# A change to a kernel

A Trainium2 kernel in Tile for eight cores. Each change is traced through the code before it is run; then its result is given, and at the end why.

## The inputs

From the reference program:

~~~python
kernel_name = 'mk_xattn_ffn_d1_seqx_r2_ea7b79'
~~~

The reference program's inputs, by name, type and shape, before any split over the cores:

~~~text
x: bfloat16 [32, 100, 512]
ctx_1024: bfloat16 [32, 722, 512]
L0_xattn_ln_g: bfloat16 [512]
L0_xattn_ln_b: bfloat16 [512]
L0_xattn_w_in: bfloat16 [1024, 512]
L0_xattn_wp_w1: bfloat16 [128, 256]
L0_xattn_wp_b1: bfloat16 [128]
L0_xattn_wp_ln_g: bfloat16 [128]
L0_xattn_wp_ln_b: bfloat16 [128]
L0_xattn_wp_w2: bfloat16 [3, 128]
L0_xattn_wp_b2: bfloat16 [3]
L0_xattn_w_out: bfloat16 [512, 1024]
L0_xattn_b_out: bfloat16 [512]
L0_ffn_W: bfloat16 [8, 512, 512]
L0_ffn_b: bfloat16 [8, 512]
L0_ffn_logits: bfloat16 [8]
L0_ffn_u: bfloat16 [8]
~~~

## The kernel

This version passes the check below.

~~~python
from contextlib import ExitStack
import concourse.bass as bass
import concourse.tile as tile
from concourse import mybir
from concourse.masks import make_identity
BF = mybir.dt.bfloat16
F32 = mybir.dt.float32
U32 = mybir.dt.uint32
AF = mybir.ActivationFunctionType
ALU = mybir.AluOpType
AX = mybir.AxisListType
NB, NQ, NM, D, H, HD = 4, 100, 722, 512, 8, 128
NT = 6
NQ_ALL, NM_ALL = 32 * NQ, 32 * NM
GROUPS = [list(range(8))]
EPS = 1e-5
def input_shard_spec():
    dim0 = (("core_a", "core_b", "hbm"), None, None)
    return {"x": dim0, "ctx_1024": dim0}
def kernel(tc, ins, outs):
    nc = tc.nc
    V, A, G, PE, SP = nc.vector, nc.scalar, nc.gpsimd, nc.tensor, nc.sync
    out = outs[0]
    rows = [min(128, NM - t * 128) for t in range(NT)]
    A.preload_act_table_set("natural_log_exp_and_others")
    with ExitStack() as st:
        cp = st.enter_context(tc.sbuf_pool(name="const", bufs=1))
        sm = st.enter_context(tc.sbuf_pool(name="small", bufs=4))
        kk = st.enter_context(tc.sbuf_pool(name="kk", bufs=2))
        c3 = st.enter_context(tc.sbuf_pool(name="ctxp", bufs=3))
        early = ExitStack()
        ep = early.enter_context(tc.sbuf_pool(name="early", bufs=1))
        wk = early.enter_context(tc.sbuf_pool(name="earlyw", bufs=2))
        kp = st.enter_context(tc.psum_pool(name="kp", bufs=3))
        tp = st.enter_context(tc.psum_pool(name="tp", bufs=2))
        mp = st.enter_context(tc.psum_pool(name="mp", bufs=3))
        st.enter_context(tc.manual_schedule(engines={mybir.EngineType.PE, mybir.EngineType.Pool, mybir.EngineType.DVE, mybir.EngineType.Activation}))
        xt = cp.tile([NQ + 1, NB, D], BF, name="xt")
        gb8 = cp.tile([8, 128], BF, name="gb8")
        ctx = [c3.tile([128, NT, D], BF, name=f"ctx{b}", tag="ctx") for b in range(NB)]
        win = ep.tile([128, H, D], BF, name="win")
        cin = ins["ctx_1024"]
        def load_ctx(b, lo, hi):
            t1 = min(hi, 5)
            SP.dma_start(
                out=ctx[b][:, lo:t1, :],
                in_=cin[b, lo * 128:t1 * 128, :].rearrange("(t p) d -> p t d", p=128),
            )
            if hi == 6:
                SP.dma_start(out=ctx[b][:rows[5], 5, :], in_=cin[b, 640:NM, :])
        wv = ins["L0_xattn_w_in"].rearrange("(h p) d -> p h d", p=128)
        A.dma_start(out=gb8[0:4, :], in_=ins["L0_xattn_ln_g"].rearrange("(k p) -> k p", p=128))
        A.dma_start(out=gb8[4:8, :], in_=ins["L0_xattn_ln_b"].rearrange("(k p) -> k p", p=128))
        load_ctx(0, 0, 3)
        SP.dma_start(out=win[:, 0:4, :], in_=wv[:, 0:4, :])
        SP.dma_start(out=win[:, 4:8, :], in_=wv[:, 4:8, :])
        load_ctx(0, 3, 6)
        SP.dma_start(out=xt[:NQ], in_=ins["x"].rearrange("b n d -> n b d"))
        uu = cp.tile([1, 8], BF, name="uu")
        lg = cp.tile([1, 8], BF, name="lg")
        A.dma_start(out=uu[:], in_=ins["L0_ffn_u"][:].unsqueeze(0))
        A.dma_start(out=lg[:], in_=ins["L0_ffn_logits"][:].unsqueeze(0))
        load_ctx(1, 0, 6)
        load_ctx(2, 0, 6)
        for b in range(NB):
            SP.dma_start(out=xt[NQ:NQ + 1, b, :], in_=ins["L0_xattn_b_out"][:].unsqueeze(0))
        w1n = cp.tile([128, 2, HD], BF, name="w1n")
        SP.dma_start(out=w1n[:], in_=ins["L0_xattn_wp_w1"].rearrange("j (c d) -> j c d", c=2))
        vecs = {}
        for nm, key in (("b1", "L0_xattn_wp_b1"), ("lng", "L0_xattn_wp_ln_g"), ("lnb", "L0_xattn_wp_ln_b")):
            vecs[nm] = cp.tile([8, HD], BF, name=nm)
            SP.dma_start(out=vecs[nm][:], in_=ins[key][:].partition_broadcast(8))
        w2 = cp.tile([8, 3, HD], BF, name="w2")
        SP.dma_start(out=w2[:], in_=ins["L0_xattn_wp_w2"][:, :].partition_broadcast(8))
        b2 = cp.tile([8, 3], BF, name="b2")
        SP.dma_start(out=b2[:], in_=ins["L0_xattn_wp_b2"][:].partition_broadcast(8))
        load_ctx(3, 0, 6)
        ident = cp.tile([128, 128], BF, name="ident")
        make_identity(nc, ident[:])
        epsc = cp.tile([128, 1], F32, name="epsc")
        G.memset(epsc[:], EPS)
        pay = cp.tile([128, 12], F32, name="pay")
        G.memset(pay[:], 0.0)
        ones8 = cp.tile([8, 128], F32, name="ones8")
        G.memset(ones8[:], 1.0)
        idx1 = cp.tile([128, NQ], BF, name="idx1")
        G.affine_select(out=idx1[:], in_=ident[:, :NQ], compare_op=ALU.not_equal, fill=1.0, base=-NQ,
                        pattern=[[0, NQ]], channel_multiplier=1)
        row1 = cp.tile([128, NQ], BF, name="row1")
        G.memset(row1[:], 0.0)
        G.memset(row1[0:1, :], 1.0)
        fb = cp.tile([128, D], BF, name="fb")
        G.memset(fb[:], 0.0)
        Rd = cp.tile([128, NB, H, NQ], BF, name="Rd")
        G.memset(Rd[:], 0.0)
        sT = [cp.tile([128, 128], BF, name=f"sT{i}") for i in range(4)]
        for i in range(4):
            G.memset(sT[i][:], 0.0)
        identf = cp.tile([128, 128], F32, name="identf")
        V.tensor_copy(identf[:], ident[:])
        offd = cp.tile([128, 128], F32, name="offd")
        V.tensor_scalar(offd[:], ident[:], -1.0, 1.0, ALU.mult, ALU.add)
        gbc = cp.tile([128, 8], F32, name="gbc")
        WT = cp.tile([128, 4, H * HD], BF, name="WT")
        cT = [cp.tile([128, 4, NM], BF, name=f"cT{b}", tag="cT", bufs=3) for b in range(NB)]
        cacc = cp.tile([128, 4, NB, 2], F32, name="cacc")
        QT = cp.tile([128, H, NB, NQ], BF, name="QT")
        qr = cp.tile([8, NB, NQ], BF, name="qr")
        Mb = [cp.tile([128, H, HD + 2], BF, name=f"Mb{b}") for b in range(NB)]
        woT = cp.tile([128, H, D], BF, name="woT")
        w1T = cp.tile([128, 2, HD], BF, name="w1T")
        wf = cp.tile([128, 4, D], BF, name="wf")
        cf = cp.tile([128, 8], F32, name="cf")
        prv = cp.tile([96, 132], F32, name="prv")
        sel = cp.tile([96, 8, 12], F32, name="sel")
        G.memset(sel[:], 0.0)
        G.affine_select(out=sel[:], in_=sel[:], compare_op=ALU.not_equal, fill=1.0, base=0,
                        pattern=[[-12, 8], [-1, 12]], channel_multiplier=1)
        sel12 = cp.tile([96, 12], F32, name="sel12")
        V.tensor_reduce(sel12[:], sel[:].rearrange("p r c -> p c r"), AX.X, ALU.add)
        xq = ep.tile([NQ, NB, D], BF, name="xq")
        xqT = ep.tile([128, 4, NB * NQ], BF, name="xqT")
        qc = ep.tile([NQ, NB, H, HD], BF, name="qc")
        cs = ep.tile([128, H, HD], BF, name="cs")
        crv = ep.tile([128, 8, HD], BF, name="crv")
        mvc = [cp.tile([128, NT, 2], F32, name=f"mvc{b}") for b in range(NB)]
        for b in range(NB):
            G.memset(mvc[b][:], 1.0)
        S = {}
        def one(shape, nm, dt=F32):
            return sm.tile(shape, dt, name=nm, bufs=1)
        def rs_act(r, v, P=128):
            A.activation(r, v, AF.Ln, bias=epsc[:P])
            A.activation(r, r, AF.Exp, scale=-0.5)
        def hs_1(key, bn, P, n, E):
            n2, t1, t2 = (one([128, n], f"{nm}{key}")[:P] for nm in ("hn", "ht", "hr"))
            mean, m2 = bn[:, :, 1], bn[:, :, 2]
            E.tensor_tensor(n2, mean, mean, ALU.mult)
            E.tensor_scalar(t1, m2, 1.0 / HD, None, ALU.mult)
            E.tensor_scalar(t2, m2, 2.0 / 127.0, 2.0, ALU.mult, ALU.min)
            E.tensor_tensor(n2, n2, t1, ALU.add)
            S["hs", key] = n2, t1, t2, m2
        def hs_act(key):
            n2, t1, _, m2 = S["hs", key]
            A.activation(n2, n2, AF.Ln, scale=float(HD))
            A.activation(t1, m2, AF.Ln, scale=1.0 / 127.0, bias=1.0)
            A.activation(n2, n2, AF.Exp, scale=-0.5)
            A.activation(t1, t1, AF.Exp, scale=-1.0)
        def hs_2(key, E, out):
            _, t1, t2, _ = S["hs", key]
            E.tensor_tensor(out, t2, t1, ALU.mult)
        def gb_stage():
            gbp = tp.tile([128, 8], BF, name="gbp", tag="tr")
            PE.transpose(gbp[:], gb8[:], ident[0:8, 0:8])
            V.tensor_copy(gbc[:], gbp[:])
        def w_stage(hf, k0, ev):
            ps = tp.tile([128, 2, 512], BF, name="wtp", tag="tr")
            for k in (k0, k0 + 1):
                for h in range(4):
                    PE.transpose(ps[:, k - k0, h * HD:(h + 1) * HD], win[:, hf * 4 + h, k * 128:(k + 1) * 128], ident[:])
            ev(WT[:, k0:k0 + 2, hf * 512:(hf + 1) * 512], ps[:])
        def ln_s(*tiles):
            bns = []
            for b, t in tiles:
                S["mv", b] = mvc[b]
                bns.append(sm.tile([128, 6], F32, name="bnc"))
                V.bn_stats(bns[-1][:rows[t]], ctx[b][:rows[t], t, :])
            for (b, t), bn in zip(tiles, bns):
                V.bn_aggr(mvc[b][:rows[t], t, :], bn[:rows[t]])
        def ln_r(b, g):
            r = one([128, 3], f"rc{b}{g}")
            rs_act(r[:], S["mv", b][:, 3 * g:3 * g + 3, 1])
            S["r", b, g] = r
        def ln_n(b, g, engines):
            r = S["r", b, g]
            nm = one([128, 3], f"nmc{b}{g}")
            V.scalar_tensor_tensor(nm[:], S["mv", b][:, 3 * g:3 * g + 3, 0], -1.0, r[:], ALU.mult, ALU.mult)
            for j in range(3):
                t = 3 * g + j
                p = rows[t]
                c = ctx[b][:p, t, :]
                if engines[j] is A:
                    A.activation(c, c, AF.Identity, bias=nm[:p, j:j + 1], scale=r[:p, j:j + 1])
                else:
                    engines[j].tensor_scalar(c, c, r[:p, j:j + 1], nm[:p, j:j + 1], ALU.mult, ALU.add)
        def c_T(b, g, ks=(0, 2)):
            ts = range(3 * g, 3 * g + 3)
            n = sum(rows[t] for t in ts)
            for k0 in ks:
                ps = tp.tile([128, 2, 384], BF, name="ctp", tag="tr")
                for k in (k0, k0 + 1):
                    for t in ts:
                        p, j = rows[t], t - 3 * g
                        PE.transpose(ps[:, k - k0, j * 128:j * 128 + p], ctx[b][:p, t, k * 128:(k + 1) * 128], ident[:p, :p])
                for k in (k0, k0 + 1):
                    A.activation(cT[b][:, k, g * 384:g * 384 + n], ps[:, k - k0, :n], AF.Identity,
                                 bias=gbc[:, 4 + k:5 + k], scale=gbc[:, k:k + 1], accum_out=cacc[:, k, b, g:g + 1])
        def x_1():
            mv = one([NQ, NB, 2], "mvx")
            bns = [sm.tile([NQ, 6], F32, name="bnx") for b in range(NB)]
            for b in range(NB):
                V.bn_stats(bns[b][:], xt[:NQ, b, :])
            for b in range(NB):
                V.bn_aggr(mv[:, b, :], bns[b][:])
            S["mvx"] = mv
        def x_2():
            r1 = one([NQ, NB], "r1")
            rs_act(r1[:], S["mvx"][:, :, 1], NQ)
            vv = one([NQ, NB], "vv")
            V.tensor_tensor(vv[:], r1[:], r1[:], ALU.mult)
            V.tensor_tensor(vv[:], vv[:], S["mvx"][:, :, 1], ALU.mult)
            S["r1"], S["vv"] = r1, vv
        def x_3():
            r2 = one([NQ, NB], "r2")
            rs_act(r2[:], S["vv"][:], NQ)
            V.tensor_tensor(r2[:], r2[:], S["r1"][:], ALU.mult)
            nmx = one([NQ, NB], "nmx")
            V.scalar_tensor_tensor(nmx[:], S["mvx"][:, :, 0], -1.0, r2[:], ALU.mult, ALU.mult)
            for b in range(NB):
                V.tensor_scalar(xq[:, b, :], xt[:NQ, b, :], r2[:, b:b + 1], nmx[:, b:b + 1], ALU.mult, ALU.add)
        def x_T():
            for k in range(4):
                ps = tp.tile([128, NB * NQ], BF, name="xtp", tag="tr")
                for b in range(NB):
                    PE.transpose(ps[:, b * NQ:(b + 1) * NQ], xq[:, b, k * 128:(k + 1) * 128], ident[:NQ, :NQ])
                A.activation(xqT[:, k, :], ps[:], AF.Identity, bias=gbc[:, 4 + k:5 + k], scale=gbc[:, k:k + 1],
                             accum_out=pay[:, k:k + 1])
        def proj(lhs, p, dst, bn, now, between=None):
            for hf in range(2):
                if hf and between:
                    between()
                ps = kp.tile([128, 512], F32, name="kps", tag="kps")
                for k in range(4):
                    PE.matmul(ps[:p], lhs[:, k, :], WT[:, k, hf * 512:(hf + 1) * 512], start=k == 0, stop=k == 3)
                A.copy(dst[:, hf * 4:hf * 4 + 4, :], ps[:p].rearrange("p (h d) -> p h d", h=4))
                if now:
                    f_stats(dst, bn, hf * 4, hf * 4 + 4)
        def f_stats(dst, bn, lo=0, hi=H):
            for h in range(lo, hi, 2):
                V.bn_stats(bn[:, h:h + 2, :].rearrange("p h s -> p (h s)"), dst[:, h:h + 2, :].rearrange("p h d -> p d h"))
        def q_proj(b):
            qb = wk.tile([NQ, H, HD], BF, name="qb", bufs=4)
            bn = wk.tile([NQ, H, 3], F32, name="bnq", bufs=4)
            proj(xqT[:, :, b * NQ:(b + 1) * NQ], NQ, qb[:], bn[:], False)
            S["q", b] = qb, bn
        def q_stats(b):
            qb, bn = S["q", b]
            f_stats(qb, bn)
            hs_1(f"q{b}", bn[:], NQ, H, G)
        def q_cen(b):
            qb, bn = S["q", b]
            G.tensor_tensor(qc[:, b], qb[:], bn[:, :, 1:2].to_broadcast([NQ, H, HD]), ALU.subtract)
        def q_hat(b):
            qb, _ = S["q", b]
            r = S["hs", f"q{b}"][0]
            qh = wk.tile([NQ, H, HD], BF, name="qh")
            V.tensor_tensor(qh[:], qb[:], r.unsqueeze(2).to_broadcast([NQ, H, HD]), ALU.mult)
            rb = wk.tile([NQ, H], BF, name="qrb")
            hs_2(f"q{b}", G, rb[:])
            S["qh", b] = qh, rb
        def q_tr(b):
            qh, rb = S["qh", b]
            ps = tp.tile([128, 9 * NQ], BF, name="qtp", tag="tr")
            for h in range(H):
                PE.transpose(ps[:, h * NQ:(h + 1) * NQ], qh[:, h, :], ident[:NQ, :NQ])
            PE.transpose(ps[:8, H * NQ:], rb[:], ident[:NQ, :NQ])
            A.copy(QT[:, :, b, :], ps[:, :H * NQ].rearrange("p (h n) -> p h n", h=H))
            V.tensor_copy(qr[:, b, :], ps[:8, H * NQ:])
        def q_diag():
            for h in range(H):
                SP.dma_start(out=Rd[h:h + 1, :, h, :], in_=qr[h:h + 1])
        def corr(hf):
            ps = mp.tile([128, 4, HD], F32, name="csp", tag="mps")
            for j in range(4):
                h = hf * 4 + j
                for b in range(NB):
                    PE.matmul(ps[:, j, :], qc[:, b, h, :], qc[:, b, h, :], start=b == 0, stop=b == NB - 1)
            A.copy(cs[:, hf * 4:hf * 4 + 4, :], ps[:])
        def corr_swap():
            with tc.collective(replica_groups=GROUPS, shared_outs=[crv[:]], sems=1) as cc:
                inc = cc.remote_dma_broadcast_einops(crv[:], cs[:], remote_sem=cc.sems[0], rearrange="R p S f -> S p R f")
                cc.wait_inc(cc.sems[0], inc, acquire=[crv[:]])
        def corr_score():
            cr = one([128, HD], "cr")
            V.tensor_reduce(cr[:], crv[:].rearrange("p r f -> p f r"), AX.X, ALU.add)
            V.tensor_tensor(cr[:], cr[:], offd[:], ALU.mult)
            junk = one([128, HD], "crj")
            V.scalar_tensor_tensor(junk[:], cr[:], 1.0, cr[:], ALU.mult, ALU.mult, accum_out=pay[:, 8:9])
        def pay_sums():
            V.tensor_reduce(pay[:, 4:8], cacc[:].rearrange("p k b g -> p k (b g)"), AX.X, ALU.add)
        def share_sums():
            pay_sums()
            ps = mp.tile([12, 128], F32, name="ptp", tag="mps")
            PE.transpose(ps[:], pay[:], identf[:])
            payT = one([12, 132], "payT")
            G.memset(payT[:], 0.0)
            A.activation(payT[:, 0:128], ps[:], AF.Copy, accum_out=payT[:, 128:129])
            with tc.collective(replica_groups=GROUPS, shared_outs=[prv[:]], sems=1) as cc:
                inc = cc.remote_dma_broadcast_einops(prv[:], payT[:], remote_sem=cc.sems[0], repeat="R c p -> S (R c) p")
                cc.wait_inc(cc.sems[0], inc, acquire=[prv[:]])
        def k_tile(b, t, between=None):
            if t == 0:
                Kb = kk.tile([128, NT, H, HD], BF, name="Kb")
                Kh = kk.tile([128, NT, H, HD + 2], BF, name="Kh")
                bn = kk.tile([128, NT, H, 3], F32, name="bnk")
                V.memset(bn[:, NT - 1], 1.0)
                S["k", b] = Kb, Kh, bn
            Kb, Kh, bn = S["k", b]
            p = rows[t]
            proj(cT[b][:, :, t * 128:t * 128 + p], p, Kb[:p, t], bn[:p, t], 6 * b + t > 20, between)
        def k_stats(b, t):
            Kb, _, bn = S["k", b]
            f_stats(Kb[:rows[t], t], bn[:rows[t], t])
        def k_hs(b, lo, hi, E=None):
            bn = S["k", b][2]
            key = f"k{b}{lo}"
            hs_1(key, bn[:, lo:hi].rearrange("p t h s -> p (t h) s"), 128, (hi - lo) * H, E or G)
            for u in range(lo, hi):
                S["kg", b, u] = key, u - lo
        def k_ratio(b, lo, hi, E=None):
            hs_2(f"k{b}{lo}", E or G, S["k", b][1][:, lo:hi, :, HD].rearrange("p t h -> p (t h)"))
        def k_hat(b, t, E=None):
            E = E or G
            Kb, Kh, _ = S["k", b]
            key, j = S["kg", b, t]
            r = S["hs", key][0]
            p = rows[t]
            E.tensor_tensor(Kh[:p, t, :, 0:HD], Kb[:p, t], r[:p, j * H:(j + 1) * H].unsqueeze(2).to_broadcast([p, H, HD]), ALU.mult)
        def m_stage(b, i):
            Kb, Kh, _ = S["k", b]
            h0 = 3 * i
            n = min(3, H - h0)
            ps = mp.tile([128, 3, HD + 1], F32, name="mps", tag="mps")
            for j in range(n):
                for t in range(NT):
                    p = rows[t]
                    PE.matmul(ps[:, j, :], Kb[:p, t, h0 + j, :], Kh[:p, t, h0 + j, 0:HD + 1], start=t == 0, stop=t == NT - 1)
            A.copy(Mb[b][:, h0:h0 + n, 0:HD + 1], ps[:, :n, :])
        mlast = []
        def m_last(lo, hi):
            b = NB - 1
            Kb, Kh, _ = S["k", b]
            if lo == 0:
                for i in range(3):
                    mlast.append(mp.tile([128, 3, HD + 1], F32, name="mpl", tag="mps"))
            for h in range(H):
                for t in range(lo, hi):
                    p = rows[t]
                    PE.matmul(mlast[h // 3][:, h % 3, :], Kb[:p, t, h, :], Kh[:p, t, h, 0:HD + 1],
                              start=t == 0 and h % 3 == 0, stop=t == NT - 1 and h in (2, 5, 7))
            if hi == NT:
                for i in range(3):
                    n = min(3, H - 3 * i)
                    ev = V.tensor_copy if i == 1 else A.copy
                    ev(Mb[b][:, 3 * i:3 * i + n, 0:HD + 1], mlast[i][:, :n, :])
        def ffn_1():
            gm = one([1, 8], "gm")
            A.activation(gm[:], uu[:], AF.Ln)
            V.tensor_scalar(gm[:], gm[:], -1.0, 1e-18, ALU.mult, ALU.max)
            S["gm"] = gm
        def ffn_2():
            gm = S["gm"]
            A.activation(gm[:], gm[:], AF.Ln)
            V.scalar_tensor_tensor(gm[:], gm[:], -1.0, lg[:], ALU.mult, ALU.add)
            mx = one([1, 8], "mx")
            V.max(mx[:], gm[:])
            mi = one([1, 8], "mi", U32)
            V.max_index(mi[:], mx[:], gm[:])
            idx = SP.value_load(mi[0:1, 0:1], min_val=0, max_val=7)
            SP.dma_start(out=wf[:], in_=ins["L0_ffn_W"][bass.ds(idx, 1), :, :].rearrange("o (k p) e -> p (o k) e", p=128))
            SP.dma_start(out=fb[0:1, :], in_=ins["L0_ffn_b"][bass.ds(idx, 1), :])
        won = []
        def load_won(i):
            w = c3.tile([128, NT, D], BF, name=f"won{i}", tag="ctx")
            won.append(w[:, 0:4, :])
            SP.dma_start(out=w[:, 0:4, :], in_=ins["L0_xattn_w_out"].rearrange("(c p) e -> p c e", p=128)[:, :, i * D:(i + 1) * D])
        def wo_stage(h):
            ps = tp.tile([128, 2, D], BF, name="wop", tag="tr")
            for j in range(2):
                for c in range(4):
                    PE.transpose(ps[:, j, c * 128:(c + 1) * 128], won[h // 4][:, c, (h % 4 + j) * 128:(h % 4 + j + 1) * 128], ident[:])
            A.copy(woT[:, h:h + 2, :], ps[:])
        def w1_stage():
            ps = tp.tile([128, 2, HD], BF, name="w1p", tag="tr")
            for c in range(2):
                PE.transpose(ps[:, c, :], w1n[:, c, :], ident[:])
            V.tensor_copy(w1T[:], ps[:])
        def co_1():
            ps = mp.tile([128, 12], F32, name="gsp", tag="mps")
            PE.matmul(ps[:], prv[:, 0:128], sel12[:], start=True, stop=True)
            gs = one([128, 8], "gs")
            V.tensor_scalar(gs[:, 0:4], ps[:, 0:4], 1.0 / NQ_ALL, None, ALU.mult)
            V.tensor_scalar(gs[:, 4:8], ps[:, 4:8], 1.0 / NM_ALL, None, ALU.mult)
            ghl = one([128, 2, 8], "ghl", BF)
            V.tensor_copy(ghl[:, 0, :], gs[:])
            V.tensor_tensor(ghl[:, 1, :], gs[:], ghl[:, 0, :], ALU.subtract)
            S["g"] = ghl
        def co_2():
            gv = S["g"][:].rearrange("p i (s k) -> p k i s", s=2)
            ps = mp.tile([128, H, 2, 2], F32, name="gps", tag="mps")
            for h in range(H):
                for k in range(4):
                    PE.matmul(ps[:, h], WT[:, k, h * HD:(h + 1) * HD], gv[:, k], start=k == 0, stop=k == 3)
            fsb = one([128, H, 2, 2], "fsb")
            V.tensor_copy(fsb[:], ps[:])
            ft = one([128, 2, H], "ft")
            V.tensor_tensor(ft[:].rearrange("p s h -> p h s"), fsb[:, :, 0, :], fsb[:, :, 1, :], ALU.add)
            fhl = one([128, 2, 2, H], "fhl", BF)
            V.tensor_copy(fhl[:, 0], ft[:])
            V.tensor_tensor(fhl[:, 1], ft[:], fhl[:, 0], ALU.subtract)
            S["f"] = fhl
            ps = mp.tile([8, 1], F32, name="dps", tag="mps")
            PE.matmul(ps[:], sel[:, :, 8], prv[:, 128:129], start=True, stop=True)
            dc = one([8, 1], "dc")
            V.tensor_scalar(dc[:], ps[:], 2.0 ** -60, None, ALU.max)
            S["dc"] = dc
        def co_3():
            fhl, dc = S["f"], S["dc"]
            A.activation(dc[:], dc[:], AF.Ln)
            A.activation(dc[:], dc[:], AF.Exp, scale=0.5)
            A.activation(dc[:], dc[:], AF.Exp, scale=-5.0 / (NQ_ALL * HD * HD))
            ps = mp.tile([128, HD], F32, name="h1p", tag="mps")
            n = 0
            for i in range(2):
                for s in range(2):
                    PE.matmul(ps[:H, :], fhl[:, i, s, :], w1T[:, s, :], start=n == 0, stop=n == 3)
                    n += 1
            h1 = one([8, HD], "h1")
            V.tensor_tensor(h1[:], ps[:H, :], vecs["b1"][:], ALU.add)
            bn = one([8, 6], "bn8")
            mv = one([8, 2], "mv8")
            V.bn_stats(bn[:], h1[:])
            V.bn_aggr(mv[:], bn[:])
            S["h1"], S["mv8"] = h1, mv
        def co_4():
            h1, mv = S["h1"], S["mv8"]
            r8 = one([8, 1], "r8")
            rs_act(r8[:], mv[:, 1:2], 8)
            V.tensor_scalar(h1[:], h1[:], mv[:, 0:1], r8[:], ALU.subtract, ALU.mult)
            V.tensor_tensor(h1[:], h1[:], vecs["lng"][:], ALU.mult)
            V.tensor_tensor(h1[:], h1[:], vecs["lnb"][:], ALU.add)
            V.tensor_scalar(h1[:], h1[:], 0.0, None, ALU.max)
            lo = one([8, 3, HD], "lo")
            V.tensor_tensor(lo[:], w2[:], h1[:].unsqueeze(1).to_broadcast([8, 3, HD]), ALU.mult)
            l3 = one([8, 3], "l3")
            V.tensor_reduce(l3[:], lo[:], AX.X, ALU.add)
            V.tensor_tensor(l3[:], l3[:], b2[:], ALU.add)
            m3 = one([8, 1], "m3")
            V.tensor_reduce(m3[:], l3[:], AX.X, ALU.max)
            V.tensor_scalar(l3[:], l3[:], m3[:], None, ALU.subtract)
            S["l3"] = l3
        def co_5():
            l3 = S["l3"]
            s3 = one([8, 1], "s3")
            A.activation(l3[:], l3[:], AF.Exp, accum_out=s3[:])
            V.reciprocal(s3[:], s3[:])
            V.tensor_scalar(l3[:], l3[:], s3[:], None, ALU.mult)
            ca = one([8, 1], "ca")
            V.scalar_tensor_tensor(ca[:], l3[:, 1:2], S["dc"][:], l3[:, 0:1], ALU.mult, ALU.add)
            dg = one([8, 8], "dg")
            V.tensor_scalar(dg[:], identf[:8, :8], ca[:], None, ALU.mult)
            S["dg"], S["ww"] = dg, l3[:, 2:3]
        def co_6():
            ps = mp.tile([128, 8], F32, name="cfp", tag="mps")
            PE.matmul(ps[:], ones8[:], S["dg"][:], start=True, stop=True)
            V.tensor_copy(cf[:], ps[:])
            for h in range(H):
                if h % 2:
                    A.activation(QT[:, h], QT[:, h], AF.Copy, scale=cf[:, h:h + 1])
                else:
                    V.tensor_scalar(QT[:, h], QT[:, h], cf[:, h:h + 1], None, ALU.mult)
        def o_s(b):
            ps = tp.tile([8, 128], BF, name="stp", tag="tr")
            PE.transpose(ps[:], Mb[b][:, :, HD], ident[:])
            V.tensor_scalar(sT[b][:8], ps[:], S["ww"], None, ALU.mult)
        def o_mix(b):
            oT = lp.tile([128, H, NQ], BF, name="oT")
            for hf in range(2):
                ps = tp.tile([128, 4, NQ], F32, name="ops", tag="tr")
                for j in range(4):
                    h = hf * 4 + j
                    PE.matmul(ps[:, j, :], Mb[b][:, h, 0:HD], QT[:, h, b, :], start=True, stop=False)
                    PE.matmul(ps[:, j, :], sT[b][:], Rd[:, b, h, :], start=False, stop=True)
                ev = V.tensor_copy if hf else A.copy
                ev(oT[:, hf * 4:hf * 4 + 4, :], ps[:])
            S["oT", b] = oT
        def o_x(b):
            ps = kp.tile([128, D], F32, name="yps", tag="kps")
            PE.matmul(ps[:NQ], idx1[:NQ + 1], xt[:, b, :], start=True, stop=False)
            S["y", b] = ps
        def o_proj(b):
            oT, ps = S["oT", b], S["y", b]
            for h in range(H):
                PE.matmul(ps[:NQ], oT[:, h, :], woT[:, h, :], start=False, stop=h == H - 1)
            bn = sm.tile([NQ, 6], F32, name="bnf")
            mv = sm.tile([NQ, 2], F32, name="mvf")
            V.bn_stats(bn[:], ps[:NQ])
            V.bn_aggr(mv[:], bn[:])
            r = sm.tile([NQ, 1], F32, name="rf")
            rs_act(r[:], mv[:, 1:2], NQ)
            x1 = lp.tile([NQ, D], F32, name="x1")
            A.copy(x1[:], ps[:NQ])
            xh = lp.tile([NQ, D], BF, name="xh")
            V.tensor_scalar(xh[:], ps[:NQ], mv[:, 0:1], r[:], ALU.subtract, ALU.mult)
            S["xh", b], S["x1", b] = xh, x1
        def o_T(b):
            xh = S["xh", b]
            ps = tp.tile([128, 4, NQ], BF, name="ftp", tag="tr")
            for k in range(4):
                PE.transpose(ps[:, k, :], xh[:, k * 128:(k + 1) * 128], ident[:NQ, :NQ])
            fT = lp.tile([128, 4, NQ], BF, name="fT")
            A.copy(fT[:], ps[:])
            S["fT", b] = fT
        def o_ffn(b, cc):
            fT, x1 = S["fT", b], S["x1", b]
            ps = kp.tile([128, D], F32, name="fps", tag="kps")
            PE.matmul(ps[:NQ], row1[:], fb[:], start=True, stop=False)
            for k in range(4):
                PE.matmul(ps[:NQ], fT[:, k, :], wf[:, k, :], start=False, stop=k == 3)
            fin = lp.tile([NQ, D], BF, name="fin")
            V.tensor_tensor(fin[:], ps[:NQ], x1[:], ALU.add)
            inc = cc.remote_dma_broadcast_einops(every[b][:], fin[:], remote_sem=cc.sems[b], repeat="R p f -> S p R f")
            cc.wait_inc(cc.sems[b], inc, acquire=[every[b][:]])
            SP.dma_start(out=out.rearrange("(r b) p f -> b p r f", b=NB)[b], in_=every[b][:])
        def open_late():
            early.close()
            p = st.enter_context(tc.sbuf_pool(name="late", bufs=2, reuse_waits="tile"))
            return p, [p.tile([NQ, 8, D], BF, name=f"every{b}", tag="every", bufs=NB) for b in range(NB)]
        gb_stage()
        w_stage(0, 0, A.copy)
        w_stage(0, 2, A.copy)
        ln_s((0, 0), (0, 1), (0, 2))
        ln_r(0, 0)
        ln_n(0, 0, (A, V, G))
        w_stage(1, 0, V.tensor_copy)
        w_stage(1, 2, V.tensor_copy)
        c_T(0, 0)
        ln_s((0, 3), (0, 4), (0, 5))
        ln_r(0, 1)
        ln_n(0, 1, (V, G, G))
        ln_at = {2: [6], 3: [7, 8], 4: [9, 10], 5: [11], 6: [12, 13], 7: [14, 15], 8: [16, 17], 9: [18, 19], 10: [20, 21],
                 11: [22, 23]}
        steps = {}
        def at(n, f, *a):
            steps.setdefault(n, []).append((f, a))
        def run(n):
            for f, a in steps.pop(n, ()):
                f(*a)
        at(-0.5, x_1)
        at(0, x_2)
        at(1, x_3)
        at(1, c_T, 0, 1)
        at(0, ffn_1)
        at(1, ffn_2)
        at(3, x_T)
        for b in range(NB):
            at(4 + b, q_proj, b)
            at(4.5 + b, q_stats, b)
            at(5 + b, q_cen, b)
            at(11, hs_act, f"q{b}")
            at(13 + b, q_hat, b)
            at(14 + b, q_tr, b)
        for n, ms in ln_at.items():
            at(n - 0.8, ln_s, *((m // 6, m % 6) for m in ms))
            for m in ms:
                b, t = m // 6, m % 6
                if m % 3 == 2:
                    at(n, ln_r, b, t // 3)
                    at(n + 0.5, ln_n, b, t // 3, (A, G, G))
                    at(n + 1.5, c_T, b, t // 3, (0,))
                    at(n + 2, c_T, b, t // 3, (2,))
        for n in range(21):
            at(n + 0.5, k_stats, n // 6, n % 6)
        for b in range(NB):
            for lo, hi in ((0, 3), (3, 6)) if b < 3 else ((0, 3), (3, 5), (5, 6)):
                late = b == 3 and lo > 0
                n = 6 * b + hi - 1 + (0 if late else 0.5)
                at(n, k_hs, b, lo, hi, V if late else G)
                at(n + 0.5, hs_act, f"k{b}{lo}")
                if not late:
                    at(n + 0.5, k_ratio, b, lo, hi)
                    for u in range(lo, hi):
                        at(n + 0.5 + (u - lo) * (1 if b < 3 else 0.5), k_hat, b, u)
        for b, n in ((0, 11), (1, 16)):
            at(n, m_stage, b, 0)
            at(n, m_stage, b, 1)
            at(n + (b > 0), m_stage, b, 2)
        at(8, load_won, 0)
        at(11, load_won, 1)
        at(9, corr, 0)
        at(9, corr, 1)
        at(9, corr_swap)
        at(11, w1_stage)
        at(12, corr_score)
        at(13, share_sums)
        at(14, wo_stage, 0)
        at(15, wo_stage, 2)
        at(17.1, q_diag)
        at(17, wo_stage, 4)
        at(18, wo_stage, 6)
        at(15, co_1)
        at(15.5, co_2)
        at(16.5, co_3)
        at(16.5, co_4)
        at(18, co_5)
        at(19, co_6)
        at(20, o_s, 0)
        at(20, o_s, 1)
        at(20, o_mix, 0)
        at(21, m_stage, 2, 0)
        at(21, m_stage, 2, 1)
        at(21, o_x, 0)
        at(21, o_proj, 0)
        at(22, m_stage, 2, 2)
        at(22, o_mix, 1)
        at(22, o_T, 0)
        at(22.5, o_s, 2)
        lp = every = None
        for n in range(24):
            run(n - 0.8)
            k_tile(n // 6, n % 6, lambda: run(n - 0.5))
            run(n)
            run(n + 0.1)
            if n == 17:
                lp, every = open_late()
        rest = {}
        for n in sorted(steps):
            for f, a in steps[n]:
                rest.setdefault(f.__name__, []).append((f, a))
        print(rest)
        k_ratio(3, 3, 5, V)
        k_hat(3, 3)
        k_hat(3, 4, V)
        hs_act("k35")
        m_last(0, 3)
        k_ratio(3, 5, 6, V)
        k_hat(3, 5, V)
        o_x(1)
        o_proj(1)
        with tc.collective(replica_groups=GROUPS, shared_outs=[e[:] for e in every], sems=NB) as cc:
            o_ffn(0, cc)
            m_last(3, 5)
            o_mix(2)
            m_last(5, 6)
            o_T(1)
            o_x(2)
            o_proj(2)
            o_s(3)
            o_ffn(1, cc)
            o_mix(3)
            o_T(2)
            o_x(3)
            o_proj(3)
            o_ffn(2, cc)
            o_T(3)
            o_ffn(3, cc)
~~~

## The check

Each version is built for the chip and then run in the instruction-level simulator with its race detector on. The run must end, and the outputs must be finite and agree with the reference within bounds. A version can fail by a data race, a semaphore race, a deadlock, NaN or inf, wrong values, a read of memory that it has not written, or a refusal by the build. The simulator fills memory that was never written with NaN and refuses most reads of bytes that still belong to an earlier tile. Tile gives a tile its slot at its first write; tiles of one tag take their slots in the order in which the code first writes them, while other ready work may be reordered; a deadlock over slots is found when the kernel is built.

## Change 1, to the kernel above

~~~diff
--- before.py
+++ after.py
@@ -193,8 +193,11 @@
                         p, j = rows[t], t - 3 * g
                         PE.transpose(ps[:, k - k0, j * 128:j * 128 + p], ctx[b][:p, t, k * 128:(k + 1) * 128], ident[:p, :p])
                 for k in (k0, k0 + 1):
-                    A.activation(cT[b][:, k, g * 384:g * 384 + n], ps[:, k - k0, :n], AF.Identity,
-                                 bias=gbc[:, 4 + k:5 + k], scale=gbc[:, k:k + 1], accum_out=cacc[:, k, b, g:g + 1])
+                    o, i, s = cT[b][:, k, g * 384:g * 384 + n], ps[:, k - k0, :n], cacc[:, k, b, g:g + 1]
+                    if b >= 2 and k % 2:
+                        V.scalar_tensor_tensor(o, i, gbc[:, k:k + 1], gbc[:, 4 + k:5 + k].to_broadcast([128, n]), ALU.mult, ALU.add, accum_out=s)
+                    else:
+                        A.activation(o, i, AF.Identity, bias=gbc[:, 4 + k:5 + k], scale=gbc[:, k:k + 1], accum_out=s)
         def x_1():
             mv = one([NQ, NB, 2], "mvx")
             bns = [sm.tile([NQ, 6], F32, name="bnx") for b in range(NB)]
@@ -253,9 +256,9 @@
         def q_hat(b):
             qb, _ = S["q", b]
             r = S["hs", f"q{b}"][0]
-            qh = wk.tile([NQ, H, HD], BF, name="qh")
+            qh = qb
             V.tensor_tensor(qh[:], qb[:], r.unsqueeze(2).to_broadcast([NQ, H, HD]), ALU.mult)
-            rb = wk.tile([NQ, H], BF, name="qrb")
+            rb = wk.tile([NQ, H], BF, name="qrb", bufs=4)
             hs_2(f"q{b}", G, rb[:])
             S["qh", b] = qh, rb
         def q_tr(b):
@@ -557,8 +560,8 @@
             at(4 + b, q_proj, b)
             at(4.5 + b, q_stats, b)
             at(5 + b, q_cen, b)
-            at(11, hs_act, f"q{b}")
-            at(13 + b, q_hat, b)
+            at(10 + b, hs_act, f"q{b}")
+            at(10.5 + b, q_hat, b)
             at(14 + b, q_tr, b)
         for n, ms in ln_at.items():
             at(n - 0.8, ln_s, *((m // 6, m % 6) for m in ms))
@@ -566,7 +569,7 @@
                 b, t = m // 6, m % 6
                 if m % 3 == 2:
                     at(n, ln_r, b, t // 3)
-                    at(n + 0.5, ln_n, b, t // 3, (A, G, G))
+                    at(n + 0.5, ln_n, b, t // 3, (A, G, G) if b == 1 else (A, V, V) if b == 2 else (V, V, V))
                     at(n + 1.5, c_T, b, t // 3, (0,))
                     at(n + 2, c_T, b, t // 3, (2,))
         for n in range(21):
@@ -580,7 +583,7 @@
                 if not late:
                     at(n + 0.5, k_ratio, b, lo, hi)
                     for u in range(lo, hi):
-                        at(n + 0.5 + (u - lo) * (1 if b < 3 else 0.5), k_hat, b, u)
+                        at(n + 0.5 + (u - lo) * (1 if b < 3 else 0.5), k_hat, b, u, V if b == 1 and u in (1, 4) else G)
         for b, n in ((0, 11), (1, 16)):
             at(n, m_stage, b, 0)
             at(n, m_stage, b, 1)
~~~

### Trace

1. The hunks, in order.
 - `c_T`: for b >= 2 and odd k, the evacuation of PSUM tag "tr" into `cT[b]`, with its sum into `cacc`, moves from ACT to `V.scalar_tensor_tensor`.
 - `q_hat`: `qh = qb`, so the multiply is in place and tag "qh" disappears; "qrb" gets `bufs=4`.
 - Schedule: `hs_act` for q goes from 11 to 10+b, and `q_hat` from 13+b to 10.5+b.
 - `ln_n`: the engine lists for b = 2 and b = 3 use VectorE instead of GpSimd.
 - `k_hat`: VectorE takes b = 1, u = 1 and 4; G is passed explicitly otherwise.

2. Operands of the new vector instruction. `i` is `ps[:, k - k0, :n]`, bf16 in PSUM; the scalar is `gbc[:, k:k + 1]`, fp32 [128,1]; in1 is `gbc[:, 4 + k:5 + k]` broadcast to [128, n]; out is bf16 in SBUF. For g=0, n = 384; for g=1, n = 128+128+82 = 338. All three shapes agree. The Trainium skill's PSUM page allows one PSUM tensor input per VectorE instruction, read in any dtype at an element-aligned start. Here there is exactly one, at byte offset 768 for k odd. Both SBUF operands start at partition 0. Mixed input dtypes occur already in `ffn_2` (fp32 `gm`, bf16 `lg`). The operands meet the stated rules.

3. Value and accumulator. (i*g)+b equals the Identity activation with scale g and bias b. Does `accum_out` give a sum? `corr_score` uses the same call with op1 mult for a sum of squares; here op1 is add, so a plain sum and a fold by op1 coincide. Does it read the old destination? `cacc` has no memset. The skill's Vector engine page describes an accumulator output as a second instruction with no inputs, which writes where the accumulator goes. Stale `cacc` bytes are therefore not read. The destination is fp32, which leaves no low-precision sum.

4. Coverage of `cacc`. The index [k, b, g] is written by ACT for k = 0, 2, and by ACT or VectorE for k = 1, 3; no entry is dropped. The reader is `pay_sums` inside `share_sums` at 13. The last writer is m = 23: `ln_r` at 11, `ln_n` at 11.5, `c_T` with k0=0 at 12.5 and with k0=2 at 13. The `ln_at` loop registers that `c_T` before `at(13, share_sums)`, so the writer precedes the reader in code, and the cross-engine edge is Tile's.

5. Can ACT and VectorE read the one PSUM bank at once? `ps` is [128,2,384] bf16, 1536 bytes, one bank; ACT reads bytes 0-767 and VectorE 768-1535. The Trainium skill's PSUM page says even two reads of one bank and quadrant collide. Tile tracks accesses by bank and serialises any two engines on the same bank within a tensor. Both halves belong to the one tile `ps`, so the second read waits. No conflict remains.

6. Tag "cT" with three slots. `cT[3]` takes the slot of `cT[0]`, first written at 11.5. Its first write is ACT's k=0, followed by VectorE's k=1. The last readers of `cT[0]` are the matmuls of `k_tile(0, 5)` at n=5, earlier in the code. PE, ACT, VectorE and GpSimd are manually scheduled in code order, so that wait points backwards. Tag "tr" is released after both evacuations, also before later PE code needs a slot.

7. In-place `q_hat`. Who still needs the raw `qb`? `f_stats` at 4.5+b and `q_cen` at 5+b read it; `q_hat` comes at 10.5 to 13.5. The write-after-read on GpSimd's `q_cen` is the same tile, hence tracked. `corr` reads `qc`, not `qb`. `q_tr` at 14+b reads the scaled values. Output and input addresses are identical element by element, with no shifted overlap. `qb` has `bufs=4` for four batches, so holding it until `q_tr` costs no reuse.

8. Do the new times run? `run(n)` at n = 10..13 executes `hs_act` for q0..q3. Keys 10.5, 11.5, 12.5, 13.5 run in `run(n - 0.5)` of n = 11..14. `q_tr` runs at 14..17, each after its `q_hat`; all halves are exact floats. Batch 0: 10, 10.5, 14. Batch 3: 13, 13.5, 17, before `open_late()`, which follows `run(17)`. `hs_1` for q3 ran at 7.5. The order holds.

9. Slots of "qrb". By 13.5 four tiles have been written, and the first reader is `q_tr(0)` at 14. Two slots would have made the third write at 12.5 wait for later code; the new `bufs=4` gives all four a place. That suspicion closes on the changed declaration.

10. Space. "qh" removes two 2048-byte slots and "qrb" adds two small padded ones, so early shrinks. The late pool reuses the region with `reuse_waits="tile"`; its size is untouched, and `every` is announced through the collective's `shared_outs`, opened after the early users in code.

11. `ln_n` on VectorE. For b=2: (A, V, V); for b=3: all V. The branch `tensor_scalar(c, c, r, nm, mult, add)` has fp32 [p,1] scalars; for t=5, p = 82 matches `ctx[b][:82, 5]`. `nm` is produced just before on VectorE and the same-engine dependency gets a Tile semaphore. `ctx` slots for `won0` and `won1` are released after `c_T` of b=1 and b=2 at 7 and 10, before loads at 8 and 11.

12. `k_hat` on VectorE for b=1. u=1 runs at 9.5 (n = 8.5, +0.5, +1 per tile gives 9, 10, 11; corrected: u=1 at 10), u=4 at 13. `hs_act` k10 at 9 and k13 at 12 precede. The write is columns 0..127; GpSimd's `k_ratio` writes column 128: disjoint bytes. `m_stage(1, 0)` at 16 reads afterwards. Leftover steps stay only `hs_act` k35 at 23.5, called by hand below the loop.

13. Weighing. The riskiest access is the paired ACT and VectorE read of one "tr" bank, closed by `ps` being one tile whose same-bank accesses are serialised; the in-place `qb` is closed by its `bufs=4` and code order. A residual doubt is a builder check on the new fused accumulate. No fault was established; the forecast is a pass.

Verdict before the run: it passes the check (chance of passing: 86 in 100).

### Result

The version passed the check.

## Why change 1 passed

A near version deadlocked:

~~~text
concourse.bass_interp.DeadlockException: Deadlock detected!
Tile qrb_1129 (needed by I-1130, InstTensorTensor from kernel.py::151) is waiting for a slot of tag 'qrb' (without tag= or offset=, a tile's tag is its name) of pool 'earlyw' (bufs=2); all of that tag's slots are held by qrb_1064, qrb_967.
Tile qh_1127 (needed by I-1128, InstTensorTensor from kernel.py::260) is waiting for a slot of tag 'qh' (without tag= or offset=, a tile's tag is its name) of pool 'earlyw' (bufs=2); all of that tag's slots are held by qh_1062, qh_965.
If the tiles on a line above must be live at the same time, raise bufs= for their tag or give some of them another tag.
[cut]
~~~

From that version to this one:

~~~diff
--- before.py
+++ after.py
@@ -257,7 +257,7 @@
             qb, _ = S["q", b]
             r = S["hs", f"q{b}"][0]
-            qh = wk.tile([NQ, H, HD], BF, name="qh")
+            qh = qb
             V.tensor_tensor(qh[:], qb[:], r.unsqueeze(2).to_broadcast([NQ, H, HD]), ALU.mult)
-            rb = wk.tile([NQ, H], BF, name="qrb")
+            rb = wk.tile([NQ, H], BF, name="qrb", bufs=4)
             hs_2(f"q{b}", G, rb[:])
             S["qh", b] = qh, rb
~~~

Moving `q_hat` to 10.5+b while `q_tr` stays at 14+b puts all four `q_hat` calls (10.5, 11.5, 12.5, 13.5) before the first `q_tr`, at 14. In code order four scaled q tiles and four ratio tiles are therefore live together. The lines that keep this right are `qh = qb`, whose tile was declared with `bufs=4`, and `rb = wk.tile(..., name="qrb", bufs=4)`. The in-place multiply is safe because `f_stats` and `q_cen` read the raw `qb` earlier, and `corr` reads `qc`.

The near version differs only in these lines, with `qh` and `qrb` in pool `earlyw` at `bufs=2`. Its message shows the third tile of each tag waiting, with both slots held (`qh_1062, qh_965`; `qrb_1064, qrb_967`). Only `q_tr(0)`, and after it `q_tr(1)`, could free a slot. The cycle likely closes because VectorE and PE follow code order: PE's transpose of `pay` in `share_sums` at 13 stands before `q_tr(0)`, and needs `pay_sums` on VectorE, which stands behind the blocked third `q_hat` at 12.5. The printed message does not show that link.

The kernel before the change had two slots too, but `q_hat` at 13+b and `q_tr` at 14+b kept one tile live. The rule comes from the message and the code: tiles live together need that many slots of their tag.

On a chip. No chip run of this version is shown, and a pass in the simulator leaves that open.

The trace in hindsight. The deciding steps are 7 and 9: step 9 counts four `qrb` tiles before `q_tr(0)` at 14, and step 7 finds `qb` has `bufs=4`. Step 9 foretold the near version's wait at 12.5 for `qrb`; `qh` needed the same count and step 7 gives it.

Step 1 is false for b = 3: "use VectorE instead of GpSimd"; there (A, G, G) becomes (V, V, V), so the first tile leaves ScalarE. Step 12 first says "u=1 runs at 9.5" and itself corrects this to 10.

The result settles, in the simulator, the accumulate doubt of steps 3 and 13. No step rests on left-out lines.

To carry over. When a producer's step is moved earlier and its reader stays put, count the tiles of each tag written before the first tile's last reader and compare that number with the tag's `bufs`. For a buffer reused in place, also check that the readers of its old contents come first.
